# A change to a kernel

A Trainium2 kernel in raw Bass for eight cores. Each change is traced through the code before it is run; then its result is given, and at the end why.

## The inputs

From the reference program:

~~~python
kernel_name = 'mk_adj_seq_d4_adj_128_a8b0b7'
~~~

The reference program's inputs, by name, type and shape, before any split over the cores:

~~~text
x: float32 [8, 2048, 128]
adj: int32 [2048, 2048]
L0_gnn_W: float32 [128, 128]
L0_gnn_a_src: float32 [128]
L0_gnn_a_dst: float32 [128]
L0_gnn_ln_gamma: float32 [128]
L0_gnn_ln_beta: float32 [128]
L1_gnn_Wq: float32 [128, 128]
L1_gnn_Wk: float32 [128, 128]
L1_gnn_Wv: float32 [128, 128]
L1_gnn_Wo: float32 [128, 128]
L1_gnn_bo: float32 [128]
L1_gnn_ln1_g: float32 [128]
L1_gnn_ln1_b: float32 [128]
L1_gnn_W1: float32 [128, 256]
L1_gnn_b1: float32 [256]
L1_gnn_W2: float32 [256, 128]
L1_gnn_b2: float32 [128]
L1_gnn_ln2_g: float32 [128]
L1_gnn_ln2_b: float32 [128]
L2_gnn_Wq: float32 [128, 128]
L2_gnn_Wk: float32 [128, 128]
L2_gnn_Wv: float32 [128, 128]
L2_gnn_Wo: float32 [128, 128]
L2_gnn_bo: float32 [128]
L2_gnn_ln1_g: float32 [128]
L2_gnn_ln1_b: float32 [128]
L2_gnn_W1: float32 [128, 256]
L2_gnn_b1: float32 [256]
L2_gnn_W2: float32 [256, 128]
L2_gnn_b2: float32 [128]
L2_gnn_ln2_g: float32 [128]
L2_gnn_ln2_b: float32 [128]
L3_gnn_W: float32 [128, 128]
L3_gnn_a_src: float32 [128]
L3_gnn_a_dst: float32 [128]
L3_gnn_ln_gamma: float32 [128]
L3_gnn_ln_beta: float32 [128]
~~~

## The kernel

This version passes the check below. Parts that the changes do not touch are left out, as marked.

~~~python
import numpy as np
import concourse.bass as bass
from concourse import mybir
from contextlib import ExitStack
F32 = mybir.dt.float32
I32 = mybir.dt.int32
BF16 = mybir.dt.bfloat16
ONE_HOT = mybir.dt.float8e4
ALU = mybir.AluOpType
ACT = mybir.ActivationFunctionType
AX = mybir.AxisListType
CORES = 8
P = 128
N, D = 2048, 128
RT = N // P
# ... lines 16 to 18 left out
C = 9
EDGES = C * P
NARROW, NARROW_C = 2, 7
CUTS = {9: (0, 3, 6, 9), 7: (0, 3, 5, 7)}
WIDE = 3
FIRST_LOADS, LATER_LOADS = 2 * 3, 2 * 2 + 2 * 14
GS = 2
GROUPS = RT // GS
PER_TILE = len(CUTS[C]) - 1
PER_GROUP = GS * PER_TILE
CHUNKS = RT * PER_TILE
W2 = GS * D
G = GS * HEADS
IDLE_PRODUCTS = 8
HOTS = 3
HOT_LAG = 1
SUM_ROOMS = PER_GROUP
POOL_HOT = 2
RING = 6
BLK = 64
NBLK = N // BLK
COL_OFS, COL_LOC, TABW = NBLK, NBLK + 1, NBLK + 2
BIG = 2.0 ** 100
TINY = 1.0e-30
SLOPE = 0.2
SPACER = 160
EPS = 1e-5
SCALE = float(HD) ** -0.5
HW = D + 2
# ... lines 48 to 53 stand in the diff
    return range(*CUTS[width(t)][k:k + 2])
def after(eng, sem, value):
    if value > 0:
        eng.wait_ge(sem, value)
class Semaphores:
    def __init__(self, nc):
        self.nc, self.made, self.phase = nc, {}, 0
    def get(self, name):
        if name not in self.made:
            self.made[name] = self.nc.alloc_semaphore(f"{name}_phase{self.phase}")
        return self.made[name]
    def renew(self):
        if self.made:
            self.nc.clear_and_free_semaphores(list(self.made.values()))
            self.nc.all_engine_barrier()
        self.made, self.phase = {}, self.phase + 1
class Steps:
    def __init__(self, eng, sem):
        self.eng, self.sem, self.n = eng, sem, 0
    def done(self, ins):
        ins.then_inc(self.sem, 1)
        self.n += 1
        return self.n
    def wait(self):
# ... lines 78 to 81 left out
def build(nc, a, out, layers=4):
    ctx = ExitStack()
    with ctx:
# ... lines 85 to 88 left out
        starts = nc.dram_tensor("starts", (GROUPS, G, EDGES + 2), BF16).ap()
        masks = [nc.dram_tensor(f"masks{t}", (P, N), BF16).ap() for t in range(RT)]
        kv = {L: nc.dram_tensor(f"kv{L}", (N, 2 * D), F32).ap() for L, kind in enumerate(KINDS) if kind == "tf"}
# ... lines 92 to 99 left out
        select_bits = sb("select_bits", [P, RT, C, P], ONE_HOT)
        neighbour = sb("neighbour", [P, RT, C], I32)
        first_edge = sb("first_edge", [P, GROUPS, C, GS])
# ... lines 103 to 107 left out
        for L, kind in enumerate(KINDS):
            if kind == "tf":
                w[L] = dict(qkv=sb(f"wqkv{L}", [P, 3 * D]), wo=sb(f"wo{L}", [P, D]), w1=sb(f"w1{L}", [P, FFN]),
                            w2=sb(f"w2{L}", [P, FC, D]), b1=sb(f"b1{L}", [P, FC]), rows=sb(f"rows{L}", [1, 2, D]),
                            gb=sb(f"gb{L}", [P, 4, D]))
            else:
                w[L] = dict(w=sb(f"w{L}", [P, HW]), av=sb(f"av{L}", [P, 2]), turned=sb(f"wt{L}", [P, D]),
                            dst=sb(f"dst{L}", [P, P]), gb=sb(f"gb{L}", [P, 2, D]))
        arena = sb("arena", [P, ARENA])
        def carve(*shapes):
            at, views = 0, []
            for shape in shapes:
# ... lines 120 to 122 left out
                if len(shape) > 1:
                    v = v.rearrange(f"p ({' '.join(names)}) -> p {' '.join(names)}", **dict(zip(names[:-1], shape)))
# ... lines 125 to 129 left out
        bank = [pair[i // 2][:, i % 2 * 512:(i % 2 + 1) * 512] for i in range(4)] + [ctx.enter_context(nc.psum_tensor(f"bank{i}", [P, 512], F32))[:] for i in range(4, 8)]
        e = dict(nc=nc, a=a, out=out, sem=sem, kv=kv, ident=ident, ident_low=ident_low, ones=ones, below=below,
# ... lines 132 to 143 left out
class Projection:
    def __init__(self, e, L, kind, views, banks, sem):
# ... lines 146 to 148 left out
        self.x_turned, self.stage, self.h, self.sj = views
        new = lambda name: sem(f"project_{name}")
        self.turned, self.copied, self.product, self.kept = new("turned"), new("copied"), new("product"), new("kept")
        self.staged = new("staged")
        self.stored = [new("stored0"), new("stored1")]
    def turn_pe(self, pe, g, x_ready, value):
# ... lines 155 to 158 left out
        after(pe, self.staged, g - self.deep + 1)
        after(pe, self.kept, g - self.deep + 1 if self.kind == "tf" else 0)
# ... lines 161 to 169 left out
    def multiply_pe(self, pe, g):
# ... lines 171 to 175 left out
        if self.kind == "tf":
# ... lines 177 to 185 left out
    def evacuate_act(self, act, g):
# ... lines 187 to 190 left out
        if self.kind == "tf":
            act.copy(self.e["q"][:, GS * g:GS * g + GS, :], A[:, W2:2 * W2].rearrange("p (b d) -> p b d", b=GS)).then_inc(self.kept, 1)
            after(act, self.stored[g % 2], 16 * GS * (g // 2))
            act.copy(self.stage[:, g % 2, :], Bk).then_inc(self.staged, 1)
        else:
            act.copy(self.h[:, GS * g:GS * g + GS, :], Bk[:, 0:GS * HW].rearrange("p (b n) -> p b n", b=GS))
            act.copy(self.sj[:, g * W2:(g + 1) * W2], A[:, W2:2 * W2]).then_inc(self.staged, 1)
    def store_sp(self, sp, g, x_ready, value):
        if self.kind == "tf":
            sp.wait_ge(self.staged, g + 1)
            for b in range(GS):
                t = GS * g + b
                sp.dma_start(self.e["kv"][self.L][t * P:(t + 1) * P, :], self.stage[:, g % 2, b * 2 * D:(b + 1) * 2 * D]
                             ).then_inc(self.stored[g % 2], 16)
        if self.kind == "out":
            sp.wait_ge(x_ready, value)
            rows = self.e["out"][GS * g * P:GS * (g + 1) * P, :].rearrange("(b p) d -> p b d", p=P)
            sp.dma_start(rows, self.e["x"][:, GS * g:GS * g + GS, :]).then_inc(self.stored[g % 2], 16)
    def all_stored(self, sp):
        if self.kind != "gat":
            for s in range(2):
                sp.wait_ge(self.stored[s], 16 * (GS if self.kind == "tf" else 1) * (GROUPS // 2))
class Norm:
    def __init__(self, e, sem, name, gb, gamma, y, views, rooms=1):
        self.e, self.gamma, self.beta, self.y, self.rooms = e, gb[:, gamma, :], gb[:, gamma + 1, :], y, rooms
        self.normal, self.stats, self.mv, self.log, self.rs = views
        self.s = {k: sem(f"{name}_{k}") for k in ("added", "counted", "moments", "logs", "inverted", "centred", "out")}
# ... lines 218 to 225 left out
    def root_act(self, act, g):
        act.wait_ge(self.s["moments"], g + 1)
        act.activation(self.log, self.mv[:, :, 1], ACT.Ln, bias=self.e["eps_col"][:, 0:1]).then_inc(self.s["logs"], 1)
        act.wait_ge(self.s["logs"], g // self.rooms + 1)
        act.activation(self.rs, self.log, ACT.Exp, scale=-0.5).then_inc(self.s["inverted"], 1)
# ... lines 231 to 243 left out
def graph_attention(e, L, first, last):
    nc, a, sem, carve, bank, pair = e["nc"], e["a"], e["sem"], e["carve"], e["bank"], e["pair"]
    ident, ones, x, w = e["ident"], e["ones"], e["x"], e["w"][L]
    follow = "out" if last else "tf"
    SCORES, TURNED, ROOMS = (3, 6, 2) if first else (5, 8, 2)
    TURN = bank[0:3] if first else bank[0:3] + bank[4:7]
    SUMS = bank[3:4] if first else [bank[3], bank[7]]
    shapes = ((RT, HW), (N,), (2, N), (2 if first else 1, N // 2), (SCORES, N), (N,), (TURNED, 4 * P), (W2,), (2, 4 * D), (W2,), (GS, 6),
              (ROOMS * GS, 2), (ROOMS * GS,), (ROOMS * GS,), (RT,), (RT,), (RT,), (RT,), (RT,))
    (h, sj, adj_rows, bias, score, sj_low, turned, x_turned, stage, normal, stats, mv, log, rs, top, shift, den, inv_den,
     si_down) = carve(*shapes)
    setup_at = sum(int(np.prod(shape)) for shape in shapes)
# ... lines 256 to 259 left out
    bias_of = lambda t: bias[:, t % 2, :] if first else mask_rows[:, t % MASKS, :]
    project = Projection(e, L + 1, follow, ([x_turned], stage, None, None), [(bank[6], bank[7])], sem)
    own = Projection(e, L, "gat", ([turned[:, i, 0:W2] for i in range(3)], None, h, sj), [bank[2:4], bank[4:6], bank[6:8]],
# ... lines 263 to 270 left out
    bias_made, topped, shifted, lowered, sloped, raised = (sem("bias_made"), sem("topped"), sem("shifted"), sem("lowered"), sem("sloped"),
                                                            sem("raised"))
    LOWERED = 1 + (GROUPS if first else 1)
# ... lines 274 to 276 left out
    def has(k, lag=0):
        return 0 <= k - lag < RT
    def has_group(g):
        return 0 <= g < GROUPS
    LAG = 2
# ... lines 282 to 306 left out
    if first:
        sizes = dict(iota2=(EDGES,), edge_id=(C,), keep64=(C * BLK // 2,), ones_blk=(NBLK,), zeros=(NBLK,),
                     cnt=(NBLK,), tab=(RT, TABW), hi=(RT, TABW // 2), lo=(RT, TABW // 2), minus_sum=(RT,), total=(RT,), over=(RT,), row_over=(1,),
                     far=(EDGES,), got=(C, TABW), rank=(C,), base=(C,), blk=(C,),
                     rank2=(RT * C // 2,), blk_base=(4, C), local=(C,), gidx=(4, C), unused=(C,),
                     flags=(2, C, GS, HEADS), ablk=(3, C, BLK // 2), diag_junk=(P // 2,), search=(2 * C * NBLK,), within=(C * BLK,), start_row=(2, EDGES // 2 + 1), inner=(C,), col=(C,), spacer=(SPACER,))
        everything = carve((setup_at,), *sizes.values())
        s = dict(zip(sizes, everything[1:]))
        s["hi"], s["lo"] = s["hi"].bitcast(BF16), s["lo"].bitcast(BF16)
        search, within = s["search"], s["within"].bitcast(BF16)
        s["le"], s["part"] = (search[:, i * C * NBLK:(i + 1) * C * NBLK].rearrange("p (c k) -> p c k", c=C) for i in range(2))
        s["half"] = search.bitcast(BF16)[:, 0:N // 2].rearrange("p (k j) -> p k j", k=NBLK)
        s["nz"], s["cum"] = (within[:, i * C * BLK:(i + 1) * C * BLK].rearrange("p (c j) -> p c j", c=C) for i in range(2))
# ... lines 320 to 333 left out
    with nc.Block() as block:
        @block.sync
        def _(sp):
            def load(t):
                after(sp, bias_made, t - 1)
                sp.dma_start(adj_rows[:, t % 2, :], adj_tile(t)).then_inc(adj_in[t % 2], 16)
            def load_mask(t):
                after(sp, topped, t - MASKS + 1)
                sp.dma_start(mask_rows[:, t % MASKS, :], mask_tile(t)).then_inc(mask_in[t % MASKS], 16)
            def store_mask(t):
                sp.wait_ge(bias_made, t + 1)
                sp.dma_start(mask_tile(t), bias_of(t)).then_inc(masks_out[t % 2], 16)
            if first:
                half = RT // 2
                load_weights(sp, (0,), first_w_in, parts=(0,))
                for i in range(2):
                    sp.dma_start(x[:, i * half:(i + 1) * half, :], a["x"][i * half * P:(i + 1) * half * P, :].rearrange(
                        "(t p) d -> p t d", p=P)).then_inc(x_in[i], 16)
            for k in range(RT + 14):
                if has(k):
                    if first:
# ... lines 355 to 357 left out
                if first and has(k, 1):
                    store_mask(k - 1)
                if first and k == 2:
                    load_weights(sp, (0, 3), w_in, parts=(1,))
                if first and 3 <= k < 7:
                    load_weights(sp, (1 + (k - 3) // 2,), w_in, parts=((k - 3) % 2,))
                if first and has(k, 7) and (k - 7) % 2 == 1:
                    g = (k - 7) // 2
                    sp.wait_ge(turn_read, start_turn(g, QUADS))
                    sp.dma_start(e["starts"][g], s["start_row"][0:G, g % 2, :]).then_inc(starts_out[g % 2], 16)
                if k % 2 == 0 and has_group((k - 12) // 2):
                    g = (k - 12) // 2
                    project.store_sp(sp, g, norm.s["out"], g + 1)
            project.all_stored(sp)
            if first:
                for i in range(2):
                    sp.wait_ge(masks_out[i], 16 * (RT // 2))
                    sp.wait_ge(starts_out[i], 16 * (GROUPS // 2))
        @block.gpsimd
        def _(g):
            if first:
                any_dt = dict(allow_small_or_imprecise_dtypes=True)
# ... lines 380 to 387 left out
                g.affine_select(out=s["keep64"].rearrange("p (t b) -> p t b", b=BLK),
                                in_=ones[:, 0:1].broadcast_to([P, C * BLK]).rearrange("p (t b) -> p t b", b=BLK),
                                compare_op=ALU.is_gt, fill=0.0, base=0, pattern=[[0, C], [1, BLK]], channel_multiplier=0)
                g.memset(s["ones_blk"], 1.0)
                g.iota(s["iota2"], pattern=[[2, EDGES]], base=1, channel_multiplier=0, **any_dt)
                g.iota(s["edge_id"], pattern=[[P, C]], base=0, channel_multiplier=1, **any_dt)
# ... lines 394 to 398 left out
            def gather_blocks(t):
# ... lines 400 to 402 left out
                for c in range(width(t)):
# ... lines 404 to 406 left out
                    after(g, spaced, sum(width(i) for i in range(t)) + c)
                    g.memset(s["spacer"], 0.0).then_inc(spaced, 1)
            if first:
# ... lines 410 to 412 left out
        def _(pe):
            if first:
# ... lines 415 to 418 left out
                own_turn = lambda g: own.turn_pe(pe, g, x_in[g // (GROUPS // 2)], 16)
# ... lines 420 to 426 left out
                for g in range(GROUPS):
                    own.multiply_pe(pe, g)
                    if g + 2 < GROUPS:
                        own_turn(g + 2)
                pe.wait_ge(own.staged, GROUPS)
# ... lines 432 to 462 left out
            def turn_probs(t, quarters):
                pe.wait_ge(raised, t + 1)
# ... lines 465 to 471 left out
            def gather_values(t, quarters):
                after(pe, norm.s["added"], t - len(SUMS) + 1)
# ... lines 474 to 481 left out
            for k in range(RT + 14):
# ... lines 483 to 490 left out
                if first and has(k, 3) and (k - 3) % 2 == 1:
                    turn_starts((k - 3) // 2)
                if first and has(k):
                    prefix_sums(k)
                if first and has(k, 1):
                    look_up(k - 1)
                if k % 2 == 0 and has_group((k - 10) // 2):
                    g = (k - 10) // 2
                    if first and g == 0:
                        pe.wait_ge(w_in, 16 * LATER_LOADS)
                    project.turn_pe(pe, g, norm.s["out"], g + 1)
                    project.multiply_pe(pe, g)
        @block.scalar
        def _(act):
            if first:
# ... lines 506 to 510 left out
                own.turn_act(act, 0)
# ... lines 512 to 516 left out
                own.turn_act(act, 1)
                for g in range(GROUPS):
                    own.evacuate_act(act, g)
                    if g + 2 < GROUPS:
                        own.turn_act(act, g + 2)
# ... lines 522 to 545 left out
            def raise_scores(t):
                act.wait_ge(shifted, t + 1)
                act.activation(score[:, t % SCORES, :], score[:, t % SCORES, :], ACT.Exp, bias=shift[:, t:t + 1],
                               accum_out=den[:, t:t + 1]).then_inc(raised, 1)
# ... lines 550 to 552 left out
            for k in range(RT + 14):
                if (k - LAG - 6) % 4 == 0 and has_group((k - LAG - 6) // 2):
                    norm.root_act(act, (k - LAG - 6) // 2 + 1)
                if has(k, LAG):
                    raise_scores(k - LAG)
                if first and has(k, 1):
# ... lines 559 to 561 left out
                if first and has(k, 3) and (k - 3) % 2 == 1:
                    keep_starts((k - 3) // 2)
                if first and has(k, 1):
                    keep_rows(k - 1)
                    keep_select(k - 1)
                if k % 2 == 0 and has_group((k - 10) // 2):
                    g = (k - 10) // 2
                    project.turn_act(act, g)
                    project.evacuate_act(act, g)
        @block.vector
        def _(v):
# ... lines 573 to 583 left out
            def put_diag(t):
                if first:
# ... lines 586 to 592 left out
            def lower_row():
                parts = GROUPS if first else 1
                for i in range(parts):
                    if first:
                        v.wait_ge(own.staged, i + 1)
# ... lines 598 to 610 left out
            def turn_top(t):
                one = slice(t, t + 1)
                v.wait_ge(topped, t + 1)
                v.tensor_scalar(shift[:, one], top[:, one], -0.1 * BIG, -1.0, ALU.max, ALU.mult).then_inc(shifted, 1)
# ... lines 615 to 645 left out
            def find(t, u):
# ... lines 647 to 654 left out
                if for_column:
# ... lines 656 to 658 left out
                    v.wait_ge(blk_in[u % 3], 16 * sum(width(i) for i in range(u % 3, u + 1, 3)))
# ... lines 660 to 704 left out
            def add_residual(t):
                v.wait_ge(raised, t + 1)
# ... lines 707 to 709 left out
                v.scalar_tensor_tensor(x[:, t, :], SUMS[t % len(SUMS)][:, 0:D], inv_den[:, t:t + 1], x[:, t, :], ALU.mult, ALU.add
                                       ).then_inc(norm.s["added"], 1)
            for k in range(RT + 14):
                if has(k, LAG + 2):
                    add_residual(k - LAG - 2)
                if (k - LAG - 3) % 2 == 0 and has_group((k - LAG - 3) // 2):
                    v.wait_ge(norm.s["added"], GS * ((k - LAG - 3) // 2) + GS)
                    norm.moments_dve(v, (k - LAG - 3) // 2)
                if first:
# ... lines 719 to 749 left out
                pairs, late = divmod(k - LAG - 6, 4)
                if late < 2 and has_group(2 * pairs + late):
                    g = 2 * pairs + late
                    if first and g == 0:
                        v.wait_ge(w_in, 16 * LATER_LOADS)
                    norm.apply_dve(v, g, x[:, GS * g:GS * g + GS, :])
            if first:
# ... lines 757 to 760 left out
def transformer(e, L, last):
    nc, a, sem, carve, bank, pair = e["nc"], e["a"], e["sem"], e["carve"], e["bank"], e["pair"]
    ident, ones, x, w = e["ident"], e["ones"], e["x"], e["w"][L]
    q, kv = e["q"], e["kv"][L]
    follow = "out" if last else KINDS[L + 1]
    (h, sj, kv_ring, weighted, prod, score, turned, row_max, start_row, prob, select, o, den, o_turned, y1, normal, x1,
     x1_turned, hidden, y2, stats, mv, log, rs, x_turned, hot, own_rows, own_prod, own_score, low, high, shares, normal2, stats2, mv2, log2,
     rs2) = carve(
        (RT, HW), (N,), (RING, C, 2 * D), (SUM_ROOMS, WIDE, VW), (2, WIDE, D), (2, C, GS, HEADS), (EDGES,), (EDGES,),
        (2, EDGES // 2 + 1), (2, C, GS, 2 * HEADS), (SUM_ROOMS, WIDE, P), (2, GS, D), (GS, HEADS), (W2,), (W2,), (W2,), (W2,), (W2,), (FC, W2),
        (W2,), (GS, 6), (GS, 2), (GS,), (GS,), (W2,), (HOTS, WIDE, P), (2, GS, 2 * D), (W2,), (GS, HEADS), (GS, HEADS), (GS, HEADS), (2, GS * HEADS), (W2,), (GS, 6),
        (GS, 2), (GS,), (GS,))
    stage = carve((2, 4 * D))[0]
    start_row = start_row.bitcast(BF16)
    project_views = ([x_turned], stage, h, sj)
    project = Projection(e, L + 1, follow, project_views, [(bank[2], bank[3])], sem)
    project_dense = Projection(e, L + 1, follow, project_views, [(bank[6], bank[7])], sem)
    tile_of = lambda y: lambda g, b: y[:, b * D:(b + 1) * D]
    norm1 = Norm(e, sem, "norm1", w["gb"], 0, tile_of(y1), (normal, stats, mv, log, rs))
    norm2 = Norm(e, sem, "norm2", w["gb"], 2, tile_of(y2), (normal2, stats2, mv2, log2, rs2))
# ... lines 781 to 784 left out
    spread, prod_made, score_made, tp_full, tp_read = sem("spread"), sem("prod_made"), sem("score_made"), sem("tp_full"), sem("tp_read")
    scans, maxima_full, shifted, raised, den_put, widened, weighed, summed = (sem("scans"), sem("maxima_full"), sem("shifted"), sem("raised"), sem("den_put"),
                                                                sem("widened"), sem("weighed"), sem("summed"))
    own_in, own_steps, apart, own_raised = [sem("own_in0"), sem("own_in1")], sem("own_steps"), sem("apart"), sem("own_raised")
    o_ready = sem("o_ready")
    o_tr, o_copied, y1_prod, x1_tr, x1_copied, h_prod, h_relu, y2_prod = (
        sem(n) for n in ("o_tr", "o_copied", "y1_prod", "x1_tr", "x1_copied", "h_prod", "h_relu", "y2_prod"))
    TURNS = PER_TILE
    TURN = (bank[4], bank[2], bank[3])
    MAXIMA = bank[4][:, 0:C * G]
    def chunk_cols(t, k):
        cuts = CUTS[width(t)]
        return slice(cuts[k], cuts[k + 1])
    def edges_in(t, k):
        return 16 * sum(chunk_cols(u, k).stop - chunk_cols(u, k).start for u in range(t % RING, t + 1, RING))
    def chunk(n):
        t, k = divmod(n, PER_TILE)
        return t, t // GS, t % GS, chunk_cols(t, k)
    def chunks_of(g, part, parts):
        size = PER_GROUP // parts
        return range(PER_GROUP * g + size * part, PER_GROUP * g + size * part + size)
    class Tail:
        @staticmethod
        def turn_o_pe(pe, g):
            pe.wait_ge(o_ready, GS * g + GS)
            after(pe, x1_copied, g)
            for b in range(GS):
                tr = pe.transpose(A[:, b * P:(b + 1) * P], o[:, g % 2, b, :], ident[:])
            tr.then_inc(o_tr, 1)
        @staticmethod
        def project_o_pe(pe, g):
            pe.wait_ge(o_copied, g + 1)
            after(pe, h_relu, FC * g)
            for b in range(GS):
                pe.matmul(Bk[:, b * D:(b + 1) * D], o_turned[:, b * P:(b + 1) * P], w["wo"][:], start=True, stop=False)
                mm = pe.matmul(Bk[:, b * D:(b + 1) * D], ones[0:1, :], w["rows"][0:1, 0, :], start=False, stop=True)
            mm.then_inc(y1_prod, 1)
        @staticmethod
        def turn_x1_pe(pe, g):
            pe.wait_ge(norm1.s["out"], g + 1)
            for b in range(GS):
                tr = pe.transpose(A[:, b * P:(b + 1) * P], x1[:, b * D:(b + 1) * D], ident[:])
            tr.then_inc(x1_tr, 1)
        @staticmethod
        def hidden_pe(pe, g):
            pe.wait_ge(x1_copied, g + 1)
            for c in range(FC):
                mm = pe.matmul(Bk[:, c * W2:(c + 1) * W2], w["w1"][:, c * P:(c + 1) * P], x1_turned, start=True, stop=True)
            mm.then_inc(h_prod, 1)
        @staticmethod
        def feed_back_pe(pe, g):
            pe.wait_ge(h_relu, FC * g + FC)
            after(pe, norm2.s["added"], g)
            for b in range(GS):
                at = A[:, W2 + b * D:W2 + (b + 1) * D]
                for c in range(FC):
                    pe.matmul(at, hidden[:, c, b * P:(b + 1) * P], w["w2"][:, c, :], start=(c == 0), stop=False)
                mm = pe.matmul(at, ones[0:1, :], w["rows"][0:1, 1, :], start=False, stop=True)
            mm.then_inc(y2_prod, 1)
        @staticmethod
        def copy_o_act(act, g):
            act.wait_ge(o_tr, g + 1)
            after(act, y1_prod, g)
            act.copy(o_turned, A[:, 0:W2]).then_inc(o_copied, 1)
        @staticmethod
        def copy_x1_act(act, g):
            act.wait_ge(x1_tr, g + 1)
            after(act, h_prod, g)
            act.copy(x1_turned, A[:, 0:W2]).then_inc(x1_copied, 1)
        @staticmethod
        def hidden_act(act, g):
            after(act, y2_prod, g)
            for c in range(FC):
                act.wait_ge(h_prod, g + 1)
                act.activation(hidden[:, c, :], Bk[:, c * W2:(c + 1) * W2], ACT.Relu, bias=w["b1"][:, c:c + 1]).then_inc(h_relu, 1)
        @staticmethod
        def first_sum_dve(v, g):
            v.wait_ge(y1_prod, g + 1)
            v.tensor_tensor(y1.rearrange("p (b d) -> p b d", b=GS), Bk[:, 0:W2].rearrange("p (b d) -> p b d", b=GS),
                            x[:, GS * g:GS * g + GS, :], ALU.add).then_inc(norm1.s["added"], 1)
            v.wait_ge(norm1.s["added"], g + 1)
            norm1.moments_dve(v, g)
        @staticmethod
        def first_norm_dve(v, g):
            norm1.apply_dve(v, g, x1.rearrange("p (b d) -> p b d", b=GS))
        @staticmethod
        def second_sum_dve(v, g):
            v.wait_ge(y2_prod, g + 1)
            v.wait_ge(norm1.s["out"], g + 1)
            v.tensor_tensor(y2, A[:, W2:2 * W2], x1, ALU.add).then_inc(norm2.s["added"], 1)
            v.wait_ge(norm2.s["added"], g + 1)
            norm2.moments_dve(v, g)
# ... lines 877 to 886 stand in the diff
    def edges_gpsimd(pool):
        def gather(m, c):
            t, k = divmod(m, PER_TILE)
            pool.indirect_dma_start(out=kv_ring[:, t % RING, c, :], out_offset=None, in_=kv,
                                    in_offset=bass.IndirectOffsetOnAxis(ap=e["neighbour"][:, t, c:c + 1], axis=0)
                                    ).then_inc(kv_in[t % RING][k], 16)
        def widen(n, i):
            t, _, _, cols = chunk(n)
            c = cols.start + i
            return pool.tensor_copy(hot[:, n % HOTS, i, :], e["spread_bits"][:, t, c * P:(c + 1) * P])
        for m in range(CHUNKS + HOT_LAG):
            n = m - HOT_LAG
            to_gather = range(C)[chunk(m)[3]] if m < CHUNKS else range(0)
            to_widen = pool_hot(n) if n >= 0 else 0
            if m < CHUNKS and m % PER_TILE == 0:
                after(pool, weighed, PER_TILE * (m // PER_TILE - RING + 1))
            if n >= 0:
                after(pool, spread, n - HOTS + 1)
            for i in range(max(len(to_gather), to_widen)):
                if i < len(to_gather):
                    gather(m, to_gather[i])
                if i < to_widen:
                    ins = widen(n, i)
# ... lines 910 to 924 stand in the diff
        def spread_queries(n):
            t, _, _, cols = chunk(n)
            after(pe, prod_made, n - 1)
            pe.wait_ge(hot_made, n + 1)
            pe.wait_ge(hot_copied, n + 1)
            for i in range(cols.stop - cols.start):
                mm = pe.matmul(bank[n % 2][:, i * D:(i + 1) * D], hot[:, n % HOTS, i, :], q[:, t, :], start=True, stop=True)
            mm.then_inc(spread, 1)
        def turn_scores(g):
# ... lines 934 to 941 stand in the diff
                    tr = pe.transpose(TURN[k][0:G, at:at + P],
                                      score[:, g % 2, c].rearrange("p t h -> p (t h)"), ident[:])
                tr.then_inc(tp_full, 1)
        def turn_maxima(g):
            pe.wait_ge(scans, 2 * g + 2)
            for c in range(width(GS * g)):
                tr = pe.transpose(MAXIMA[:, c * G:(c + 1) * G], row_max[0:G, c * P:(c + 1) * P], ident[0:G, 0:G])
            tr.then_inc(maxima_full, 1)
        def sum_values(n):
            t, g, b, cols = chunk(n)
            pe.wait_ge(weighed, n + 1)
            pe.wait_ge(den_put, n + 1)
            pe.wait_ge(widened, n + 1)
            after(pe, o_ready, GS * g)
            at = SUMS[:, b * VW:(b + 1) * VW]
# ... lines 957 to 964 stand in the diff
        def sum_part(g, part):
            for n in chunks_of(g, part, 3):
                sum_values(n)
# ... lines 968 to 998 stand in the diff
            after(act, scans, 2 * g)
            for k in range(TURNS):
                act.wait_ge(tp_full, TURNS * g + k + 1)
                cols = cols_of(GS * g, k)
                act.copy(turned[0:G, cols[0] * P:(cols[-1] + 1) * P], TURN[k][0:G, 0:len(cols) * P]).then_inc(tp_read, 1)
        def raise_scores(g):
            act.wait_ge(shifted, g + 1)
            at = prob[:, g % 2, 0:width(GS * g), :, 0:HEADS]
            act.activation(at, at, ACT.Exp, scale=SCALE).then_inc(raised, 1)
            act.wait_ge(raised, g + 1)
        def prepare_sum(n):
            t, g, b, cols = chunk(n)
            many = cols.stop - cols.start
            after(act, summed, n - SUM_ROOMS + 1)
            act.copy(select[:, n % SUM_ROOMS, 0:many], e["select_bits"][:, t, cols, :]).then_inc(widened, 1)
            act.copy(weighted[:, n % SUM_ROOMS, 0:many, D:VW], prob[:, g % 2, cols, b, :]).then_inc(den_put, 1)
        def raise_own(g):
            act.wait_ge(apart, g + 1)
            act.activation(shares, shares, ACT.Exp, scale=SCALE).then_inc(own_raised, 1)
        def prepare_part(g, part):
            for n in chunks_of(g, part, 3):
                prepare_sum(n)
        def widen_rest(n):
            t, _, _, cols = chunk(n)
            many = cols.stop - cols.start
            after(act, spread, n - HOTS + 1)
            first = pool_hot(n)
            act.copy(hot[:, n % HOTS, first:many, :], e["spread_bits"][:, t, (cols.start + first) * P:cols.stop * P].rearrange(
                "p (c e) -> p c e", e=P)).then_inc(hot_copied, 1)
        for n in range(HOTS):
            widen_rest(n)
# ... lines 1030 to 1059 stand in the diff
            t, g, b, cols = chunk(n)
            many = cols.stop - cols.start
            r = t % RING
            v.wait_ge(kv_in[r][n % PER_TILE], edges_in(t, n % PER_TILE))
            v.wait_ge(spread, n + 1)
            after(v, score_made, n - 1)
            v.tensor_tensor(prod[:, n % 2, 0:many], bank[n % 2][:, 0:many * D].rearrange("p (c d) -> p c d", c=many),
                            kv_ring[:, r, cols, 0:D], ALU.mult).then_inc(prod_made, 1)
            v.wait_ge(prod_made, n + 1)
            if n % PER_GROUP == 0:
                after(v, shifted, g - 1)
            v.tensor_reduce(score[:, g % 2, cols, b, :], prod[:, n % 2, 0:many].rearrange("p c (h w) -> p c h w", w=HD), AX.X,
                            ALU.add).then_inc(score_made, 1)
        def sweep(g):
            v.wait_ge(tp_read, TURNS * (g + 1))
            v.wait_ge(start_in[g % 2], 16 * (g // 2 + 1))
            after(v, maxima_full, g)
            edges = width(GS * g) * P
            v.tensor_tensor_scan(row_max[0:G, 0:edges], start_row[0:G, g % 2, 0:edges], turned[0:G, 0:edges], -BIG, ALU.add, ALU.max
                                 ).then_inc(scans, 1)
            v.wait_ge(scans, 2 * g + 1)
            back = row_max[0:G, 0:edges][:, ::-1]
            v.tensor_tensor_scan(back, start_row[0:G, g % 2, 1:edges + 1][:, ::-1], back, -BIG, ALU.add, ALU.max).then_inc(scans, 1)
        def shift(g):
            v.wait_ge(maxima_full, g + 1)
            after(v, den_put, PER_GROUP * (g - 1))
# ... lines 1086 to 1090 left out
        def weigh(n):
            t, g, b, cols = chunk(n)
            many = cols.stop - cols.start
            v.wait_ge(raised, g + 1)
# ... lines 1095 to 1105 left out
        def score_own(g):
            v.wait_ge(own_in[g % 2], 16 * (g // 2 + 1))
            after(v, o_ready, GS * g)
            steps.then(v.tensor_tensor(own_prod.rearrange("p (b d) -> p b d", b=GS), own_rows[:, g % 2, :, 0:D],
                                       q[:, GS * g:GS * g + GS, :], ALU.mult))
            steps.then(v.tensor_reduce(own_score, own_prod.rearrange("p (b h w) -> p b h w", b=GS, w=HD), AX.X, ALU.add))
            steps.done(v.tensor_tensor(own_score, own_score, e["diag"][:, GS * g:GS * g + GS].rearrange("p (b a) -> p b a", a=1
                                                                                                   ).broadcast_to([P, GS, HEADS]), ALU.add))
        def set_apart(g):
            v.wait_ge(summed, PER_GROUP * (g + 1))
            steps.then(v.tensor_scalar(low, edge_total, 0.5, -BIG, ALU.is_lt, ALU.mult))
            steps.then(v.tensor_tensor(low, low, edge_top, ALU.add))
            steps.then(v.tensor_tensor(high, low, own_score, ALU.max))
            v.tensor_tensor(share[0], low, high, ALU.subtract)
            v.tensor_tensor(share[1], own_score, high, ALU.subtract).then_inc(apart, 1)
        def divide(g):
            v.wait_ge(own_raised, g + 1)
            steps.then(v.tensor_tensor(den, edge_total, share[0], ALU.mult))
            steps.then(v.tensor_tensor(den, den, share[1], ALU.add))
            steps.then(v.reciprocal(den, den))
            v.tensor_tensor(share[0], share[0], den, ALU.mult)
            steps.then(v.tensor_tensor(share[1], share[1], den, ALU.mult))
            o_now = o[:, g % 2]
            v.tensor_tensor(per_head(o_now), per_head(sums[:, :, 0:D]), over_head(share[0]), ALU.mult)
            steps.then(v.tensor_tensor(per_head(own_prod.rearrange("p (b d) -> p b d", b=GS)), per_head(own_rows[:, g % 2, :, D:2 * D]),
                                       over_head(share[1]), ALU.mult))
            v.tensor_tensor(o_now, o_now, own_prod.rearrange("p (b d) -> p b d", b=GS), ALU.add).then_inc(o_ready, GS)
        def weigh_part(g, part):
            for n in chunks_of(g, part, 3):
                weigh(n)
# ... lines 1136 to 1164 stand in the diff
    mask_made, table_in, rows_in = sem("d_mask_made"), sem("d_table_in"), sem("d_rows_in")
    k_tr, k_copied, q_tr, q_masked, bias_made = (sem(n) for n in ("d_k_tr", "d_k_copied", "d_q_tr",
                                                                          "d_q_masked", "d_bias_made"))
    scored, masked_made, topped, top_shifted, d_raised, p_tr, p_copied, d_summed, d_steps, head_made = (
        sem(n) for n in ("d_scored", "d_masked", "d_topped", "d_shifted", "d_raised", "d_p_tr", "d_p_copied", "d_summed",
                         "d_steps", "d_head_made"))
    def dense_gpsimd(pool):
        pool.affine_select(out=head_mask, in_=ones[:, 0:HEADS], compare_op=ALU.is_ge, fill=0.0, base=0,
                           pattern=[[-HD, HEADS]], channel_multiplier=1).then_inc(mask_made, 1)
        pool.wait_ge(mask_made, 1)
        pool.affine_select(out=head_mask, in_=head_mask, compare_op=ALU.is_ge, fill=0.0, base=HD - 1,
                           pattern=[[HD, HEADS]], channel_multiplier=-1).then_inc(mask_made, 1)
    def dense_sync(sp):
        sp.dma_start(keys_values, kv.rearrange("(k p) n -> p k n", p=P)).then_inc(table_in, 16)
        for t in range(RT):
            after(sp, bias_made, t)
            sp.dma_start(adj_rows, a["adj"][t * P:(t + 1) * P, :]).then_inc(rows_in, 16)
            if t % GS == GS - 1:
                project_dense.store_sp(sp, t // GS, norm2.s["out"], t // GS + 1)
        project_dense.all_stored(sp)
    def dense_tensor(pe):
        pe.wait_ge(table_in, 16)
        for k in range(RT):
            tr = pe.transpose(bank[k // 4][:, k % 4 * P:(k % 4 + 1) * P], keys_values[:, k, 0:D], ident[:])
        tr.then_inc(k_tr, 1)
        pe.wait_ge(k_copied, 2)
        for t in range(RT):
# ... lines 1192 to 1210 left out
            if t % GS == GS - 1:
                g = t // GS
                after(pe, project_dense.staged, g if follow != "out" else 0)
                after(pe, project_dense.kept, g if follow == "tf" else 0)
                Tail.turn_o_pe(pe, g)
                Tail.project_o_pe(pe, g)
                Tail.turn_x1_pe(pe, g)
                Tail.hidden_pe(pe, g)
                Tail.feed_back_pe(pe, g)
                project_dense.turn_pe(pe, g, norm2.s["out"], g + 1)
                project_dense.multiply_pe(pe, g)
    def dense_scalar(act):
# ... lines 1223 to 1225 left out
        for t in range(RT):
# ... lines 1227 to 1234 left out
            if t % GS == GS - 1:
                g = t // GS
                Tail.copy_o_act(act, g)
                norm1.root_act(act, g)
                Tail.copy_x1_act(act, g)
                Tail.hidden_act(act, g)
                norm2.root_act(act, g)
                project_dense.turn_act(act, g)
                project_dense.evacuate_act(act, g)
    def dense_vector(v):
        v.wait_ge(mask_made, 2)
        steps_done = Steps(v, d_steps)
        for t in range(RT):
# ... lines 1248 to 1274 left out
            v.sem_inc(o_ready, 1)
            if b == GS - 1:
                Tail.first_sum_dve(v, g)
                Tail.first_norm_dve(v, g)
                Tail.second_sum_dve(v, g)
                Tail.second_norm_dve(v, g)
# ... lines 1281 to 1286 left out
    with nc.Block() as block:
# ... lines 1288 to 1291 left out
        def _(sp):
            either(sp, edges_sync, dense_sync)
# ... lines 1294 to 1305 left out
def node_order():
    weights = (1.0 + np.arange(N)) ** -0.5
    weights *= N / 256 / weights.mean()
    tiles, load = [[] for _ in range(RT)], [float(P * (C - width(t))) for t in range(RT)]
# ... lines 1310 to 1332 left out
~~~

## The check

Each version is built for the chip and then run in the instruction-level simulator with its race detector on. The run must end, and the outputs must be finite and agree with the reference within bounds. A version can fail by a data race, a semaphore race, a deadlock, NaN or inf, wrong values, a read of memory that it has not written, or a refusal by the build. The simulator fills memory that was never written with NaN and refuses most reads of bytes that still belong to an earlier tile.

## Change 1, to the kernel above

~~~diff
--- before.py
+++ after.py
@@ -48,6 +48,19 @@
 VW = D + 2 * HEADS
 ARENA = 33600
 KINDS = ("gat", "tf", "tf", "gat")
+LAGS = dict(
+    turn_scores=(7, 7, 7, 7, 7, 6), copy_scores=(7, 7, 7, 7, 7, 6), sweep=(7, 7, 7, 7, 7, 6), turn_maxima=(9, 9, 9, 9, 9, 7),
+    shift=(9, 9, 9, 9, 9, 7), raised=(11, 11, 11, 11, 11, 7), prepare0=(11, 11, 11, 11, 11, 7), prepare1=(12, 12, 12, 12, 11, 7),
+    prepare2=(14, 14, 14, 14, 11, 7), weigh0=(11, 11, 11, 11, 11, 8), weigh1=(12, 12, 12, 12, 12, 8), weigh2=(14, 14, 14, 14, 12, 8),
+    own=(14, 14, 14, 14, 11, 8), sum0=(13, 13, 13, 13, 12, 8), sum1=(14, 14, 14, 14, 12, 8), sum2=(16, 16, 16, 16, 12, 8),
+    apart=(16, 16, 16, 16, 12, 9), raise_own=(18, 17, 17, 17, 13, 9), divide=(18, 17, 17, 17, 13, 10),
+    turn_o=(20, 19, 19, 18, 14, 11), project_o=(21, 20, 20, 18, 14, 11), first_sum=(21, 20, 20, 18, 15, 11),
+    first_root=(23, 21, 21, 18, 15, 11), first_norm=(23, 21, 21, 18, 15, 11), turn_x1=(25, 23, 22, 19, 16, 12),
+    hidden=(26, 23, 23, 19, 16, 12), feed_back=(27, 24, 23, 19, 16, 12), second_sum=(27, 24, 23, 20, 17, 12),
+    second_root=(29, 25, 24, 20, 17, 12), second_norm=(29, 25, 24, 20, 17, 12), turn_x=(31, 27, 25, 21, 18, 13),
+    project=(32, 28, 25, 21, 18, 13), store=(33, 28, 25, 21, 18, 13))
+def step_of(stage, g):
+    return 2 * (len(CUTS[C]) - 1) * g + LAGS[stage][max(0, g - (GROUPS - 6))]
 def width(t):
     return C if t < RT - NARROW else NARROW_C
 def cols_of(t, k):
@@ -877,10 +890,13 @@
         @staticmethod
         def second_norm_dve(v, g):
             norm2.apply_dve(v, g, x[:, GS * g:GS * g + GS, :])
-    STEPS = PER_GROUP * (GROUPS - 1) + 34
-    def due(n, lag):
-        g, late = divmod(n - lag, PER_GROUP)
-        return [g] if late == 0 and 0 <= g < GROUPS else []
+    STEPS = step_of("store", GROUPS - 1) + 1
+    def due(n, stage):
+        return [g for g in range(GROUPS) if step_of(stage, g) == n]
+    def turned_by(stage, g):
+        return sum(step_of("turn_scores", k) <= step_of(stage, g) for k in range(GROUPS))
+    def projected_at(g):
+        return sum(step_of("project", k) < step_of("turn_scores", g) for k in range(GROUPS))
     def pool_hot(n):
         cols = chunk(n)[3]
         return min(POOL_HOT, cols.stop - cols.start - 1)
@@ -910,15 +926,20 @@
             if n >= 0:
                 ins.then_inc(hot_made, 1)
     def edges_sync(sp):
+        def load_own(g):
+            after(sp, o_ready, GS * (g - 1))
+            sp.dma_start(own_rows[:, g % 2], kv[GS * g * P:GS * (g + 1) * P, :].rearrange("(b p) n -> p b n", p=P)
+                         ).then_inc(own_in[g % 2], 16)
         for n in range(STEPS):
-            for g in due(n, 0):
+            if n < CHUNKS and n % PER_GROUP == 0:
+                g = n // PER_GROUP
                 after(sp, scans, 2 * (g - 2) + 2)
                 sp.dma_start(start_row[0:G, g % 2, :], e["starts"][g]).then_inc(start_in[g % 2], 16)
-            for g in due(n, 6):
-                after(sp, o_ready, GS * (g - 1))
-                sp.dma_start(own_rows[:, g % 2], kv[GS * g * P:GS * (g + 1) * P, :].rearrange("(b p) n -> p b n", p=P)
-                             ).then_inc(own_in[g % 2], 16)
-            for g in due(n, 33):
+                if g > 0:
+                    load_own(g - 1)
+            if n == CHUNKS:
+                load_own(GROUPS - 1)
+            for g in due(n, "store"):
                 project.store_sp(sp, g, norm2.s["out"], g + 1)
         project.all_stored(sp)
     def edges_tensor(pe):
@@ -934,8 +955,8 @@
             pe.wait_ge(score_made, PER_GROUP * (g + 1))
             after(pe, shifted, g)
             after(pe, tp_read, TURNS * g)
-            after(pe, project.staged, g - 4 if follow != "out" else 0)
-            after(pe, project.kept, g - 4 if follow == "tf" else 0)
+            after(pe, project.staged, projected_at(g) if follow != "out" else 0)
+            after(pe, project.kept, projected_at(g) if follow == "tf" else 0)
             for k in range(TURNS):
                 for c in cols_of(GS * g, k):
                     at = (c - cols_of(GS * g, k)[0]) * P
@@ -957,8 +978,8 @@
             for i, c in enumerate(range(C)[cols]):
                 mm = pe.matmul(at, select[:, n % SUM_ROOMS, i, :], weighted[:, n % SUM_ROOMS, i, :], start=(c == 0), stop=(c == width(t) - 1))
             mm.then_inc(summed, 1)
-        def keep_warm(n):
-            if n >= CHUNKS:
+        def warm_up(n, g):
+            if n >= CHUNKS and g == GROUPS - 1:
                 pe.wait_ge(prod_made, CHUNKS)
                 for _ in range(IDLE_PRODUCTS):
                     pe.matmul(bank[0][:, 0:P], e["ident_low"][:], e["ident_low"][:], start=True, stop=True)
@@ -968,31 +989,37 @@
         for n in range(STEPS):
             if n < CHUNKS:
                 spread_queries(n)
-            keep_warm(n)
-            for g in due(n, 7):
+            for g in due(n, "turn_scores"):
                 turn_scores(g)
-            for g in due(n, 9):
+            for g in due(n, "turn_maxima"):
+                warm_up(n, g)
                 turn_maxima(g)
-            for g in due(n, 13):
+            for g in due(n, "turn_x1"):
+                warm_up(n, g)
+                Tail.turn_x1_pe(pe, g)
+            for g in due(n, "hidden"):
+                warm_up(n, g)
+                Tail.hidden_pe(pe, g)
+            for g in due(n, "turn_o"):
+                warm_up(n, g)
+                Tail.turn_o_pe(pe, g)
+            for g in due(n, "feed_back"):
+                warm_up(n, g)
+                Tail.feed_back_pe(pe, g)
+            for g in due(n, "project_o"):
+                warm_up(n, g)
+                Tail.project_o_pe(pe, g)
+            for g in due(n, "sum0"):
                 sum_part(g, 0)
-            for g in due(n, 14):
+            for g in due(n, "sum1"):
                 sum_part(g, 1)
-            for g in due(n, 16):
+            for g in due(n, "sum2"):
                 sum_part(g, 2)
-            for g in due(n, 20):
-                Tail.turn_o_pe(pe, g)
-            for g in due(n, 21):
-                Tail.project_o_pe(pe, g)
-            for g in due(n, 25):
-                Tail.turn_x1_pe(pe, g)
-            for g in due(n, 26):
-                Tail.hidden_pe(pe, g)
-            for g in due(n, 27):
-                Tail.feed_back_pe(pe, g)
-            for g in due(n, 31):
-                pe.wait_ge(tp_read, TURNS * min(g + 5, GROUPS))
+            for g in due(n, "turn_x"):
+                warm_up(n, g)
+                pe.wait_ge(tp_read, TURNS * turned_by("turn_x", g))
                 project.turn_pe(pe, g, norm2.s["out"], g + 1)
-            for g in due(n, 32):
+            for g in due(n, "project"):
                 project.multiply_pe(pe, g)
     def edges_scalar(act):
         def copy_scores(g):
@@ -1030,30 +1057,31 @@
         for n in range(STEPS):
             if n + HOTS < CHUNKS:
                 widen_rest(n + HOTS)
-            for g in due(n, 7):
+            for g in due(n, "raise_own"):
+                raise_own(g)
+            for g in due(n, "copy_scores"):
                 copy_scores(g)
-            for g in due(n, 11):
+            for g in due(n, "raised"):
                 raise_scores(g)
+            for g in due(n, "turn_x1"):
+                Tail.copy_x1_act(act, g)
+            for g in due(n, "hidden"):
+                Tail.hidden_act(act, g)
+            for g in due(n, "turn_o"):
+                Tail.copy_o_act(act, g)
+            for g in due(n, "second_root"):
+                norm2.root_act(act, g)
+            for g in due(n, "first_root"):
+                norm1.root_act(act, g)
+            for g in due(n, "prepare0"):
                 prepare_part(g, 0)
-            for g in due(n, 12):
+            for g in due(n, "prepare1"):
                 prepare_part(g, 1)
-            for g in due(n, 14):
+            for g in due(n, "prepare2"):
                 prepare_part(g, 2)
-            for g in due(n, 18):
-                raise_own(g)
-            for g in due(n, 20):
-                Tail.copy_o_act(act, g)
-            for g in due(n, 23):
-                norm1.root_act(act, g)
-            for g in due(n, 25):
-                Tail.copy_x1_act(act, g)
-            for g in due(n, 26):
-                Tail.hidden_act(act, g)
-            for g in due(n, 29):
-                norm2.root_act(act, g)
-            for g in due(n, 31):
+            for g in due(n, "turn_x"):
                 project.turn_act(act, g)
-            for g in due(n, 32):
+            for g in due(n, "project"):
                 project.evacuate_act(act, g)
     def edges_vector(v):
         def score_edges(n):
@@ -1136,29 +1164,30 @@
         for n in range(STEPS):
             if n < CHUNKS:
                 score_edges(n)
-            for g in due(n, 7):
+            for g in due(n, "weigh0"):
+                weigh_part(g, 0)
+            for g in due(n, "weigh1"):
+                weigh_part(g, 1)
+            for g in due(n, "weigh2"):
+                weigh_part(g, 2)
+            for g in due(n, "sweep"):
                 sweep(g)
-            for g in due(n, 9):
+            for g in due(n, "apart"):
+                set_apart(g)
+            for g in due(n, "second_sum"):
+                Tail.second_sum_dve(v, g)
+            for g in due(n, "first_sum"):
+                Tail.first_sum_dve(v, g)
+            for g in due(n, "shift"):
                 shift(g)
-            for g in due(n, 11):
-                weigh_part(g, 0)
-            for g in due(n, 12):
-                weigh_part(g, 1)
-            for g in due(n, 14):
-                weigh_part(g, 2)
+            for g in due(n, "divide"):
+                divide(g)
+            for g in due(n, "first_norm"):
+                Tail.first_norm_dve(v, g)
+            for g in due(n, "second_norm"):
+                Tail.second_norm_dve(v, g)
+            for g in due(n, "own"):
                 score_own(g)
-            for g in due(n, 16):
-                set_apart(g)
-            for g in due(n, 18):
-                divide(g)
-            for g in due(n, 21):
-                Tail.first_sum_dve(v, g)
-            for g in due(n, 23):
-                Tail.first_norm_dve(v, g)
-            for g in due(n, 27):
-                Tail.second_sum_dve(v, g)
-            for g in due(n, 29):
-                Tail.second_norm_dve(v, g)
     (_, _, keys_values, k_turned, adj_rows, bias, masked, weights_turned, q_heads, head_mask, top, top_shift,
      total) = carve((RT, HW), (N,), (RT, 2 * D), (N,), (N,), (N // 2,), (N,), (N,), (HEADS, P), (HEADS,), (1,), (1,), (1,))
     adj_rows, bias = adj_rows.bitcast(I32), bias.bitcast(BF16)
~~~

### Trace

1. The diff, in order.
- `LAGS`, `step_of`: per-stage, per-group steps, `2*3*g + LAGS[stage][max(0, g-2)]`.
- `STEPS`, `due`, `turned_by`, `projected_at`: issue order and two wait values.
- `edges_sync`: `load_own` moves to steps 6, 12, ..., 48 (`own_rows`, `own_in`).
- `turn_scores`: the waits on `project.staged` and `project.kept` take `projected_at(g)`.
- `keep_warm` becomes `warm_up` (bank[0], group 7 only).
- `edges_tensor`: order becomes turn_x1, hidden, turn_o, feed_back, project_o, sums, turn_x, project (A, Bk, SUMS, banks 2 and 3).
- `edges_scalar`: copy_x1 and hidden now stand before copy_o; raise_own is first.
- `edges_vector`: weigh first, then sweep, apart, second_sum, first_sum, shift, divide, the norms, own.

2. The table, by hand (GROUPS 8, CHUNKS 48). Indices for g=0..7 are 0,0,0,1,2,3,4,5, all inside six entries.
- turn_scores: 7,13,19,25,31,37,43,48. turn_maxima: 9,...,39,45,49.
- sum2: 16,22,28,34,40,46,48,50. apart: 16,...,46,48,51. divide: 18,24,30,35,41,47,49,52.
- turn_o: 20,26,32,37,43,48,50,53. project_o: 21,27,33,38,44,48,50,53.
- turn_x1: 25,31,37,41,46,49,52,54. hidden: 26,32,38,41,47,49,52,54.
- feed_back: 27,33,39,42,47,49,52,54. second_sum: 27,33,39,42,47,50,53,54.
- turn_x: 31,37,43,45,49,51,54,55. project: 32,38,44,46,49,51,54,55.
- STEPS = 42+13+1 = 56, so the last store at 55 is reached.

3. Do banks 2 and 3 still alternate between TURN and the projection? `turn_x` for g=0 at 31 waits `tp_read` 3*5, and turn_scores(4) is issued earlier in step 31. turn_scores(5) at 37 waits `projected_at` = 1 (project at 32). turn_scores(7) at 48 waits 4 (32,38,44,46), while turn_x(4) at 49 waits 24. No turn_scores falls between a turn_x and its project. Both wait values match the printed order.

4. Is there a cycle in the compressed end?
- Step 47: PE hidden(4), feed_back(4); ACT raise_own(5) needs apart 6 from DVE step 46, which needs summed 36 from PE step 46. DVE divide(5) needs own_raised 6 from ACT. Forward only.
- Step 48: PE turn_scores(7), turn_o(5), project_o(5), then the sums of group 6. DVE weighs, sweeps, then apart(6) waits summed 42. The sums need weighed 42, earlier on DVE. ACT copies scores, then copy_o(5). No cycle.
- Step 49: shift(7) needs turn_maxima(7); raise_scores(7) needs shift; prepare(7) needs summed up to 42, met at 48. PE feed_back(5) needs ACT hidden(5), which stands after raise_scores(7), and that needs turn_maxima(7), earlier on PE.
- Steps 50 to 55 go the same way: sum(7) needs o_ready 14 from divide(6) at 49; apart(7) follows at 51.
- SP: load_own(7) at n=48 waits o_ready 12, from divide(5) at 47; nothing ahead of it on SP needs own_in.

5. SBUF reuse. `own_prod` and `own_score`: own(6) at 47 stands after divide(5) in the step, and apart(6) follows at 48. `x1`: first_norm(3) at 39 comes after second_sum(2) in the same step, and first_norm(7) at 53 after second_sum(6). `o[g%2]`: divide(3) waits own_raised 4 from ACT step 35, behind copy_o(1), which waited `o_tr` 2. `o_turned` keeps `after(act, y1_prod, g)`. These stay ordered.

6. Warm products: `warm_up` waits `prod_made` 48 before writing bank[0], so no reader is left there.

7. Bank A. turn_o and turn_x1 write `A[:, 0:W2]`; feed_back writes `A[:, W2 + b*D:...]`; copy_o reads `A[:, 0:W2]`; second_sum reads `A[:, W2:2*W2]`. W2 = 256, so the two halves make 512 fp32 = 2 KiB. The definition of A is in left-out lines. Printed uses take banks 0 and 1 (spread) and 4, 2, 3 (TURN). SUMS, A and Bk remain for 5, 6, 7, each a [P, 512] tensor, so both halves of A lie in one bank. The Trainium skill's page on PSUM says two engines on one bank and quadrant collide even at disjoint columns, reads against reads included.

8. Before the change, step 26 on ACT had copy_o(1) ahead of hidden(0). feed_back(0) waits `h_relu` FC, raised by instructions behind copy_o(1) on a FIFO engine, so the PE write came after that read.

9. After the change, first trip:
- PE step 26: hidden(0); turn_o(1), with `o_ready` 4 and `x1_copied` 1; step 27: feed_back(0), then project_o(1).
- ACT step 26: hidden(0) with its `h_relu` increments, then copy_o(1), which waits `o_tr` 2 and `y1_prod` 1.
- feed_back(0) waits `h_relu` FC and, for g=0, nothing on `norm2.added`. It does not wait `o_copied`; only project_o(1), behind it, does.
Could another wait order them? After the last relu, ACT can start copy_o(1) reading A[0:W2] as soon as `o_tr` is 2, and PE, with turn_o(1) already issued ahead, starts writing A[W2:512]. No semaphore separates the PE write from the ACT read, and both are released by nearly the same event. The bytes are disjoint; the bank is shared.

10. Middle trips. Groups 1 and 2 at steps 32 and 33 repeat it with hidden(1), turn_o(2), feed_back(1). At 37 ACT has copy_o(3) before hidden(2) at 38, so that pair is ordered. At 43 turn_o(4) waits o_ready 10 (divide(4) at 41) and `x1_copied` 4, neither of which follows second_sum(3) at 42. PE may write A[0:W2] while DVE reads A[W2:]. Likewise turn_o(6) against second_sum(5), both at step 50, since divide(6) is at 49. turn_o(5) is safe: second_sum(4) precedes divide(5) in step 47.

11. Bk: project_o(g) waits all relus of g-1; hidden(g) follows norm1 out and hence first_sum(g). No unordered pair there.

12. Weighing. The byte-level order and the wait graph hold in every place traced, so deadlock and wrong values look unlikely. The earliest fault is feed_back(0) on PE against copy_o(1) on ACT, both in bank A, with no wait between them; turn_o(4) and turn_o(6) against second_sum come later. The doubt left is whether the detector judges by bank or by byte for disjoint columns, plus A's hidden definition. The forecast is an unordered PSUM bank access.

Verdict before the run: it fails with a data race (chance of passing: 39 in 100).

### Result

The version failed with a data race.

~~~text
PsumBankConflict: PSUM bank conflict (core 0): PE WRITE(bank6) and the earlier Activation READ(bank6) both use PSUM bank 6, partitions 0-31, and nothing orders them: the earlier instruction is Activation instruction #335 and engine PE is only synchronized with Activation instructions through #334.
Prior Instruction I-12004 : ACT TensorCopy wait:S[y1_prod_phase1]>=1 out=[dt.float32@arena_set+28466:[[33600, 128], [1, 256]]] in=[dt.float32@bank6_set:[[512, 128], [1, 256]]]  update:S[o_copied_phase1]++1
Current Instruction I-5627 :  PE Matmult wait:S[h_relu_phase1]>=2 out=[dt.float32@bank6_set+256:[[512, 128], [1, 128]]] in=[dt.float32@w21_set:[[256, 128], [1, 128]], dt.float32@arena_set+29746:[[33600, 128], [1, 128]]] start_tensor_calc=True stop_tensor_calc=False tile_size=(128, 128) tile_position=(0, 0) 
~~~

## Trying a fix

Step 9 found it: Activation #335 is copy_o(1), reading bank6 before `o_copied`; the PE write at +256 is feed_back(0), released by `h_relu` 2 at #334. Step 10's turn_o(4) and turn_o(6) need `norm2` waits, as does turn_o(7) at 53 against second_sum(6).

~~~diff
--- before.py
+++ after.py
@@ -896,4 +896,6 @@
     def turned_by(stage, g):
         return sum(step_of("turn_scores", k) <= step_of(stage, g) for k in range(GROUPS))
+    def issued(stage, n):
+        return sum(step_of(stage, k) <= n for k in range(GROUPS))
     def projected_at(g):
         return sum(step_of("project", k) < step_of("turn_scores", g) for k in range(GROUPS))
@@ -1003,7 +1005,9 @@
             for g in due(n, "turn_o"):
                 warm_up(n, g)
+                after(pe, norm2.s["added"], issued("feed_back", n - 1))
                 Tail.turn_o_pe(pe, g)
             for g in due(n, "feed_back"):
                 warm_up(n, g)
+                after(pe, o_copied, issued("turn_o", n))
                 Tail.feed_back_pe(pe, g)
             for g in due(n, "project_o"):
~~~

feed_back(0) and feed_back(1) now wait `o_copied` 2 and 3; turn_o(4), turn_o(6) and turn_o(7) wait `norm2` added 4, 6 and 7. Each count comes from PE work already issued, so no cycle appears, and the next increment needs later PE work, so no semaphore race. Bk and `x1` also recount as ordered. The remaining risk is a second hazard in left-out lines, such as those of `weigh` or the projection. Chance of passing: 85 in 100.

The patched version passed the check.

The run confirms that the patched version passes the check; it was not run on a chip. The patch cures the fault: `feed_back` waits for the issued copies, and `turn_o` for the issued second sums. The `norm2` hunk was not tested alone. Given up is the overlap of `copy_o(1)` and `copy_o(2)` with `feed_back(0)` and `feed_back(1)`, and of `turn_o(4)`, `turn_o(6)` and `turn_o(7)` with `second_sum(3)`, `second_sum(5)` and `second_sum(6)`; the rule on banks forbids each of these. Issuing `copy_o` ahead of `hidden` on ACT would also order the `copy_o` pairs; that was not run.

## Why change 1 failed

The rule is on the Trainium skill's page on PSUM: two engines may not access one bank and quadrant at once, even at disjoint columns.

Before the change, ACT issued `copy_o_act(1)` ahead of the relus of `hidden_act(0)` in step 26, so the `h_relu` wait covered the copy too on a strict FIFO engine.

A chip is exposed too: overlapping accesses raise `PSUM_COLLISION`, and readers mostly get wrong data. Not run on a chip.

The trace in hindsight. The forecast was right, and step 9 decided it. Step 1 is wrong to say that `load_own` moves: the old `due(n, 6)` already gave steps 6, 12, ..., 48; nothing rests on it.

Step 7 inferred from the printed uses, with the definition of A left out, that both halves of A share one bank; the message shows bank 6 at offsets 0 and 256. The doubt in step 12, bank or byte, is settled: by bank.

The second fault of step 10, `turn_o(4)` and `turn_o(6)` against `second_sum`, was not reported by any run. Step 10 missed a third such pair: `turn_o(7)` at 53 waits `o_ready` 16 from `divide(7)` at 52 and `x1_copied` 7, and neither follows `second_sum(6)` at 53. In the patched version `after(pe, norm2.s["added"], issued("feed_back", n - 1))` gives 4, 6 and 7 for these groups, the counts that `second_sum(3)`, `second_sum(5)` and `second_sum(6)` reach.

To carry over. When a change reorders stages on one engine's queue, check for each semaphore wait which other accesses it covered only because they were issued ahead of the increment, and compare the PSUM accesses of two engines by bank and quadrant rather than by columns.
